# A change to a kernel

A Trainium2 kernel in Tile for eight cores. Each change is traced through the code before it is run; then its result is given, and at the end why.

## The inputs

From the reference program:

~~~python
kernel_name = 'mk_seq_preln_d1_jaxref_r4_521079'
_drawn_inputs = setup_float32
def setup_float32(seed: int=0):
    np.random.seed(seed)
    _w = jnp.asarray
    def _L0_attn_setup():
        import jax, jax.numpy as jnp
        import numpy as np
        import math
        HIDDEN = 256
        HEADS = 16
        HEAD_DIM = HIDDEN // HEADS
        MAX_POS = 512
        BATCH = 2
        SEQ = 512
        key = jax.random.key(0)
        ks = jax.random.split(key, 8)
        s = 0.02
        return {'hidden_states': jax.random.normal(ks[0], (BATCH, SEQ, HIDDEN), jnp.float32), 'Wq': jax.random.normal(ks[1], (HIDDEN, HIDDEN), jnp.float32) * s, 'bq': jnp.zeros((HIDDEN,), jnp.float32), 'Wk': jax.random.normal(ks[2], (HIDDEN, HIDDEN), jnp.float32) * s, 'bk': jnp.zeros((HIDDEN,), jnp.float32), 'Wv': jax.random.normal(ks[3], (HIDDEN, HIDDEN), jnp.float32) * s, 'bv': jnp.zeros((HIDDEN,), jnp.float32), 'dist_emb': jax.random.normal(ks[4], (2 * MAX_POS - 1, HEAD_DIM), jnp.float32) * s}
    _L0_attn_in = _L0_attn_setup()
    def _L0_ffn_setup():
        import jax, jax.numpy as jnp
        import numpy as np
        TOP_K = 2
        key = jax.random.key(0)
        ks = jax.random.split(key, 7)
        B, L, D, H, E, S = (2, 512, 256, 128, 16, 512)
        s = lambda fan_in: (1.0 / np.sqrt(fan_in)).astype(np.float32)
        return {'x': jax.random.normal(ks[0], (B, L, D), jnp.float32), 'gate_w': jax.random.normal(ks[1], (E, D), jnp.float32) * s(D), 'w1': jax.random.normal(ks[2], (E, H, D), jnp.float32) * s(D), 'w2': jax.random.normal(ks[3], (E, D, H), jnp.float32) * s(H), 'sfc1': jax.random.normal(ks[4], (S, D), jnp.float32) * s(D), 'sfc2': jax.random.normal(ks[5], (S, D), jnp.float32) * s(D), 'sfc3': jax.random.normal(ks[6], (D, S), jnp.float32) * s(S)}
    _L0_ffn_in = _L0_ffn_setup()
    _d = {'L0_attn_hidden_states': _L0_attn_in['hidden_states'], 'L0_attn_Wq': _L0_attn_in['Wq'], 'L0_attn_bq': _L0_attn_in['bq'], 'L0_attn_Wk': _L0_attn_in['Wk'], 'L0_attn_bk': _L0_attn_in['bk'], 'L0_attn_Wv': _L0_attn_in['Wv'], 'L0_attn_bv': _L0_attn_in['bv'], 'L0_attn_dist_emb': _L0_attn_in['dist_emb'], 'L0_ffn_gate_w': _L0_ffn_in['gate_w'], 'L0_ffn_w1': _L0_ffn_in['w1'], 'L0_ffn_w2': _L0_ffn_in['w2'], 'L0_ffn_sfc1': _L0_ffn_in['sfc1'], 'L0_ffn_sfc2': _L0_ffn_in['sfc2'], 'L0_ffn_sfc3': _L0_ffn_in['sfc3']}
    _x0 = _d['L0_attn_hidden_states']
    _d['L0_attn_hidden_states'] = jax.random.normal(jax.random.fold_in(jax.random.key(0), 1), (8, 1024, 256), dtype=_x0.dtype)
    del _x0
    return _d
def setup_float32(seed=0):
    import zlib
    import numpy as np
    out = dict(_drawn_inputs(seed))
    spreads = {'L0_attn_bq': (0.0, 0.8), 'L0_attn_bk': (0.0, 0.8), 'L0_attn_bv': (0.0, 0.1)}
    factors = {'L0_attn_Wq': 3.877, 'L0_attn_Wk': 3.768, 'L0_attn_dist_emb': 8.0}
    for name, (base, spread) in spreads.items():
        noise = np.random.default_rng([zlib.crc32(name.encode()), seed]).standard_normal(out[name].shape)
        drawn = base * np.exp(spread * noise) if base else spread * noise
        out[name] = jnp.asarray(drawn.astype(out[name].dtype))
    for name, factor in factors.items():
        out[name] = (out[name] * factor).astype(out[name].dtype)
    return out
def setup_inputs():
    return {k: jnp.asarray(v).astype(jnp.bfloat16) for k, v in setup_float32(0).items()}
~~~

## The kernel

This version passes the check below. Parts that the changes do not touch are left out, as marked.

~~~python
import concourse.bass as bass
from concourse import mybir
BF = mybir.dt.bfloat16
F32 = mybir.dt.float32
F16 = mybir.dt.float16
A = mybir.AluOpType
AF = mybir.ActivationFunctionType
EPS = 1e-5
def input_shard_spec():
    return {"L0_attn_hidden_states": (("core_a", "core_b", "hbm"), None, None)}
def affine_band(nc, t, n, width, pattern_step):
    nc.gpsimd.memset(t, 1.0)
    nc.gpsimd.affine_select(out=t, in_=t, compare_op=A.is_ge, fill=0.0, base=0,
                            pattern=[[-width, n]], channel_multiplier=1)
    nc.gpsimd.affine_select(out=t, in_=t, compare_op=A.is_ge, fill=0.0, base=width - 1,
                            pattern=[[width, n]], channel_multiplier=-1)
def layernorm(nc, pool, dst, src, n):
    st = pool.tile([128, n, 6], F32, name="ln_st")
    mv = pool.tile([128, n, 2], F32, name="ln_mv")
    rs = pool.tile([128, n], F32, name="ln_rs")
    for i in range(n):
        nc.vector.bn_stats(st[:, i, :], src[:, i, :])
        nc.vector.bn_aggr(mv[:, i, :], st[:, i, :])
    ve = pool.tile([128, 2, n], F32, name="ln_ve")
    nc.gpsimd.memset(ve[:, 1, :], -0.5)
    nc.vector.tensor_scalar(ve[:, 0, :], mv[:, :, 1], EPS, None, op0=A.add)
    nc.gpsimd.tensor_tensor(rs[:], ve[:, 0, :], ve[:, 1, :], op=A.pow)
    for i in range(n):
        nc.vector.tensor_scalar(dst[:, i, :], src[:, i, :], mv[:, i, 0:1], rs[:, i:i + 1],
                                op0=A.subtract, op1=A.mult)
KE_MAX = 60.0
SUM_MIN = 1e-3
SUM_MAX = 1e26
def guarded_attention(tc, ident, mask, T1, T2, KM1, QTr, QT, KT, V, x_d, x2):
    nc = tc.nc
    def mm(o, l, r, start=True, stop=True):
        nc.tensor.matmul(o, l, r, start=start, stop=stop, skip_group_check=True)
    with tc.sbuf_pool(name="ga", bufs=1) as wp, tc.psum_pool(name="gps", bufs=1) as ps:
        with tc.For_i(0, 8) as i:
            qr = wp.tile([128, 16, 16], BF, name="qr")
            nc.vector.tensor_copy(qr[:], QTr[:, bass.ds(i * 16, 16), :])
            qt = wp.tile([128, 2, 128], BF, name="qt")
            nc.vector.tensor_copy(qt[:], QT[:, :, bass.ds(i * 128, 128)])
            t2 = wp.tile([128, 1144], BF, name="t2")
            nc.vector.tensor_copy(t2[:], T2[:, bass.ds(i * 128, 1144)])
            t1 = wp.tile([128, 1144], BF, name="t1")
            nc.vector.tensor_copy(t1[:], T1[:, bass.ds(896 - i * 128, 1144)])
            a = wp.tile([128, 16, 8, 16], BF, name="ga_q1")
            b = wp.tile([128, 2, 8, 128], BF, name="ga_q2")
# ... lines 50 to 52 left out
            sc = wp.tile([128, 8, 16, 128], F32, name="sc")
            for kb in range(8):
                for g in range(4):
                    kt = ps.tile([128, 4, 128], F32, name="gkt", bufs=2)
# ... lines 57 to 60 left out
                    sg = wp.tile([128, 4, 128], F32, name="gsg", bufs=2)
# ... lines 62 to 65 left out
                for g in range(4):
                    st = ps.tile([128, 512], F32, name="gst", bufs=2)
# ... lines 68 to 78 left out
            mx = wp.tile([128, 2048], F32, name="mx")
# ... lines 80 to 83 left out
            ma = wp.tile([128, 2048], BF, name="ma")
            nc.gpsimd.partition_all_reduce(ma[:], mx[:], 128, bass.bass_isa.ReduceOp.max)
            acc = ps.tile([128, 512], F32, name="gacc")
            for kb in range(8):
                s_v = sc[:, kb, :, :].rearrange("k h q -> k (h q)")
                nc.vector.tensor_tensor(s_v, s_v, ma[:], op=A.subtract)
                pr = wp.tile([128, 16, 128], BF, name="gp")
# ... lines 91 to 94 left out
            rc = wp.tile([128, 16], F32, name="grc")
            nc.vector.reciprocal(rc[:], av[:, :, 16])
            cx = wp.tile([128, 16, 16], F32, name="gcx")
            nc.vector.tensor_tensor(cx[:], av[:, :, 0:16], rc[:].unsqueeze(2).broadcast_to([128, 16, 16]), op=A.mult)
            xb = wp.tile([128, 1, 256], BF, name="gxb")
# ... lines 100 to 102 left out
def kernel(tc, ins, outs):
    nc = tc.nc
    x_d = ins["L0_attn_hidden_states"][0]
    out_d = outs[0]
    def mm(o, l, r, start=True, stop=True):
        nc.tensor.matmul(o, l, r, start=start, stop=stop, skip_group_check=True)
    with tc.sbuf_pool(name="const", bufs=1) as cp, tc.tile_pool(name="dr", bufs=1, space=bass.MemoryType.DRAM) as dpool:
        ident = cp.tile([128, 128], BF, name="ident")
        anti = cp.tile([128, 128], BF, name="anti")
        mask = cp.tile([128, 8], F32, name="mask")
        ones = cp.tile([1, 128], BF, name="ones")
        onef = cp.tile([128, 1], F32, name="onef")
        iota = cp.tile([128, 16], F32, name="iota")
        x2 = cp.tile([128, 8, 256], F32, name="x2")
        xT = cp.tile([128, 2, 1024], BF, name="xT")
        w1T = cp.tile([128, 2, 2048], BF, name="w1T")
        w2T = cp.tile([128, 1, 4096], BF, name="w2T")
        s1T = cp.tile([128, 2, 512], BF, name="s1T")
        s2T = cp.tile([128, 2, 512], BF, name="s2T")
        s3T = cp.tile([128, 4, 256], BF, name="s3T")
        gwT = cp.tile([128, 2, 16], BF, name="gwT")
        gd = dpool.tile([16, 1024], BF, name="gd")
        class Prep:
            def __init__(self, pool, blk):
                self.pool, self.blk = pool, blk
            def t(self, shape, dt, name):
                return self.pool.tile(shape, dt, name="pr_" + name, tag="pr_" + name, bufs=2)
            def norm_a(self):
                st = self.t([128, 6], F32, "st")
                nc.vector.bn_stats(st[:], x2[:, self.blk, :])
                self.mv = self.t([128, 2], F32, "mv")
                nc.vector.bn_aggr(self.mv[:], st[:])
            def norm_b(self):
                ve = self.t([128, 2], F32, "ve")
                nc.gpsimd.memset(ve[:, 1:2], -0.5)
                nc.vector.tensor_scalar(ve[:, 0:1], self.mv[:, 1:2], EPS, None, op0=A.add)
                self.rs = self.t([128, 1], F32, "rs")
                nc.gpsimd.tensor_tensor(self.rs[:], ve[:, 0:1], ve[:, 1:2], op=A.pow)
            def norm(self):
                self.norm_a()
                self.norm_b()
            def norm2(self):
                blk, mv, rs = self.blk, self.mv, self.rs
                xn = self.t([128, 256], BF, "xn")
                nc.vector.tensor_scalar(xn[:], x2[:, blk, :], mv[:, 0:1], rs[:], op0=A.subtract, op1=A.mult)
                self.xn = xn
            def turn(self):
                blk = self.blk
                nc.sync.dma_start_transpose(out=xT[:, :, blk * 128:(blk + 1) * 128], in_=self.xn[:])
            def logits(self, dst, fresh):
                blk = self.blk
                self.lg = dst
                for c in range(2):
                    mm(dst, xT[:, c, blk * 128:(blk + 1) * 128], gwT[:, c, :], start=(fresh and c == 0), stop=(c == 1))
            def gate_steps(self):
# ... lines 158 to 166 left out
                def a():
                    nc.gpsimd.memset(ds[:, 16:32], 0.0)
                    nc.vector.tensor_copy(lg[:], self.lg)
                    nc.vector.max(m8[:], lg[:])
                def b():
                    nc.vector.max_index(ix[:], m8[:], lg[:])
                    nc.vector.tensor_copy(xf[:], ix[:, 0:2])
                    nc.vector.tensor_tensor(w[:, 2:3], m8[:, 0:1], m8[:, 1:2], op=A.subtract)
                def c():
                    nc.scalar.activation(w[:, 3:4], w[:, 2:3], AF.Tanh, scale=0.5)
                def d():
                    nc.vector.tensor_scalar(w[:, 0:1], w[:, 3:4], 0.5, 0.5, op0=A.mult, op1=A.add)
                    nc.vector.tensor_scalar(w[:, 1:2], w[:, 3:4], -0.5, 0.5, op0=A.mult, op1=A.add)
                def e():
                    for k in range(2):
                        nc.vector.tensor_scalar(g2[:, k, :], iota[:], xf[:, k:k + 1], w[:, k:k + 1], op0=A.is_equal, op1=A.mult)
                def f():
                    nc.vector.tensor_tensor(ds[:, 0:16], g2[:, 0, :], g2[:, 1, :], op=A.add)
                def g():
                    for k in range(4):
                        nc.vector.transpose(dt[:, 32 * k:32 * k + 32], ds[32 * k:32 * k + 32, :])
                    nc.gpsimd.dma_start(out=gd[:, blk * 128:(blk + 1) * 128], in_=dt[0:16, :])
                return [a, b, c, d, e, f, g]
            def gates(self):
                for step in self.gate_steps():
                    step()
        with tc.sbuf_pool(name="att", bufs=1) as ap:
            T1 = ap.tile([128, 2048], BF, name="T1")
            T2 = ap.tile([128, 2048], BF, name="T2")
            KM1 = ap.tile([128, 128, 8, 16], BF, name="KM1")
            QTr = ap.tile([128, 128, 16], BF, name="QTr")
            QT = ap.tile([128, 2, 1024], BF, name="QT")
            KT = ap.tile([128, 2, 1024], BF, name="KT")
            V = ap.tile([128, 8, 16, 17], BF, name="V")
            KTr = ap.tile([128, 128, 16], BF, name="KTr")
            B2n = ap.tile([128, 16, 16], BF, name="B2n")
            bnd = ap.tile([128, 2], F32, name="bnd")
            okk = ap.tile([1, 1], F32, name="okk")
            den = ap.tile([128, 8, 16], F32, name="den")
            flag = ap.tile([1, 1], mybir.dt.int32, name="flag")
            with tc.sbuf_pool(name="attw", bufs=1) as wp, \
                    tc.psum_pool(name="psS", bufs=2) as psS, tc.psum_pool(name="psK", bufs=2) as psK, \
                    tc.psum_pool(name="psA", bufs=1) as psA:
                def slot(shape, name, dt=BF):
                    return wp.tile(shape, dt, name=name, tag="eKE", bufs=6)
                def bank2(shape, name, dt=F32):
                    return psS.tile(shape, dt, name=name, tag="st")
                def bank1(shape, name, k, dt=F32):
                    return psA.tile(shape, dt, name=name, tag=f"acc{k % 2}")
                WT = wp.tile([128, 3, 2, 256], BF, name="WT", tag="QM1", bufs=3)
                bias = wp.tile([1, 3, 256], BF, name="bias", tag="QM2", bufs=3)
                xx = slot([128, 2, 8, 256], "xx")
                x_sb, xn = xx[:, 0], xx[:, 1]
                for g in range(2):
                    nc.sync.dma_start(out=x_sb[:, 4 * g:4 * g + 4, :], in_=x_d.rearrange("(p j) c -> p j c", j=8)[:, 4 * g:4 * g + 4, :])
                E_d = ins["L0_attn_dist_emb"]
                nc.scalar.dma_start(out=B2n[:, 0:4, :], in_=E_d[511:1023, :].rearrange("(m p) d -> p m d", p=128))
                nc.scalar.dma_start(out=B2n[:, 4:11, :], in_=E_d[0:896, :].rearrange("(m p) d -> p m d", p=128))
                nc.scalar.dma_start(out=B2n[:, 12:16, :], in_=E_d[1022:1023, :].unsqueeze(1).broadcast_to([128, 4, 16]))
                nc.scalar.dma_start(out=B2n[:, 11, :], in_=E_d[1022:1023, :].broadcast_to([128, 16]))
                nc.scalar.dma_start(out=B2n[0:127, 11, :], in_=E_d[896:1023, :])
                for i in (1, 0, 2):
                    nc.gpsimd.dma_start(out=bias[:, i, :], in_=ins["L0_attn_b" + "qkv"[i]][:].unsqueeze(0))
                for i in (1, 0, 2):
                    nc.sync.dma_start_transpose(out=WT[:, i, :, :], in_=ins["L0_attn_W" + "qkv"[i]][:, :])
                nc.gpsimd.memset(ident[:], 0.0)
                nc.gpsimd.affine_select(out=ident[:], in_=ident[:], compare_op=A.not_equal, fill=1.0,
                                        base=0, pattern=[[-1, 128]], channel_multiplier=1)
                nc.gpsimd.memset(anti[:], 0.0)
                nc.gpsimd.affine_select(out=anti[:], in_=anti[:], compare_op=A.not_equal, fill=1.0,
                                        base=-127, pattern=[[1, 128]], channel_multiplier=1)
                affine_band(nc, mask[:], 8, 16, 0)
                nc.vector.memset(ones[:], 1.0)
                nc.vector.memset(onef[:], 1.0)
                nc.gpsimd.iota(iota[:], pattern=[[1, 16]], base=0, channel_multiplier=0, allow_small_or_imprecise_dtypes=True)
                BB = slot([16, 2, 2048], "BB")
                def table(rev):
                    for m4 in range(4):
                        tb = bank1([16, 512], "tb", m4)
                        for i in range(4):
                            m = 4 * m4 + i
                            mm(tb[:, i * 128:(i + 1) * 128], B2n[:, 15 - m if rev else m, :], anti[:] if rev else ident[:])
                        nc.scalar.copy(BB[:, int(rev), m4 * 512:(m4 + 1) * 512], tb[:])
                    for j in range(8):
                        if rev:
                            nc.gpsimd.dma_start(out=T1[16 * j:16 * j + 16, 0:2040], in_=BB[:, 1, 8 - j:8 - j + 2040])
                        else:
                            nc.sync.dma_start(out=T2[16 * j:16 * j + 16, 0:2040], in_=BB[:, 0, 7 - j:7 - j + 2040])
                table(False)
                layernorm(nc, wp, xn, x_sb, 8)
                xnT = slot([128, 2, 1024], "xnT")[:]
                xnTj = xnT.rearrange("h c (p j) -> h c j p", j=8)
                for c in range(2):
                    for g in range(2):
                        tp = bank1([128, 4, 128], "tp", g, BF)
                        for j in range(4):
                            nc.tensor.transpose(tp[:, j, :], xn[:, 4 * g + j, c * 128:(c + 1) * 128], ident[:])
                        if c == 0:
                            nc.vector.tensor_copy(xnTj[:, c, 4 * g:4 * g + 4, :], tp[:])
                        else:
                            nc.scalar.copy(xnTj[:, c, 4 * g:4 * g + 4, :], tp[:])
                QKn = slot([128, 2, 16, 8, 16], "QKn")
                def natural(i):
                    for g in range(2):
                        q = bank2([128, 4, 256], "nat")
                        for j in range(4):
                            mm(q[:, j, :], ones[0:1, 0:128], bias[:, i, :], start=(j % 2 == 0), stop=False)
                            for c in range(2):
                                mm(q[:, j, :], xnTj[:, c, 4 * g + j, :], WT[:, i, c, :], start=False, stop=(c == 1))
                        dst = QKn[:, i, :, 4 * g:4 * g + 4, :]
                        src = q[:].rearrange("p j (h d) -> p h j d", d=16)
                        if g == 0:
                            nc.scalar.copy(dst, src)
                        else:
                            nc.vector.tensor_copy(dst, src)
                def byrow(i, dst):
                    for h8 in range(2):
                        tp = bank2([128, 8, 128], "tp", BF)
                        for h in range(8):
                            nc.tensor.transpose(tp[:, h, :], QKn[:, i, h8 * 8 + h, :, :].rearrange("p j d -> p (j d)"), ident[:])
                        if h8 == 0:
                            nc.scalar.copy(dst[:, :, 0:8], tp[:].rearrange("r h p -> r p h"))
                        else:
                            nc.vector.tensor_copy(dst[:, :, 8:16], tp[:].rearrange("r h p -> r p h"))
                def km_mask(k0, k1):
                    for j in range(8):
                        nc.vector.tensor_scalar(KM1[:, 16 * k0:16 * k1, j, :], KTr[:, 16 * k0:16 * k1, :], mask[:, j:j + 1], None, op0=A.mult)
                qm1, qm2 = {}, {}
                def prep_jobs(s, both=True):
                    def q1(j):
                        if j == 0:
                            qm1[s] = wp.tile([128, 16, 8, 16], BF, name="QM1", tag="QM1", bufs=3)
                        nc.vector.tensor_scalar(qm1[s][:, :, j, :], QTr[:, 16 * s:16 * s + 16, :], mask[:, j:j + 1], None, op0=A.mult)
                    def q2(j):
                        if j == 0:
                            qm2[s] = wp.tile([128, 2, 8, 128], BF, name="QM2", tag="QM2", bufs=3)
                        o, i = qm2[s][:, :, j, :], QT[:, :, 128 * s:128 * s + 128]
                        if both:
                            nc.scalar.mul(o, i, mask[:, j:j + 1])
                        else:
                            nc.vector.tensor_scalar(o, i, mask[:, j:j + 1], None, op0=A.mult)
                    if both:
                        return [lambda j=j: q1(j) for j in range(8)], [lambda j=j: q2(j) for j in range(8)]
                    return [lambda f=f, j=j: f(j) for f in (q1, q2) for j in range(8)]
                def prep_q1(s):
                    for f in prep_jobs(s, False)[:8]:
                        f()
                def prep_q2(s):
                    for f in prep_jobs(s, False)[8:]:
                        f()
                natural(1)
                byrow(1, KTr)
                km_mask(0, 1)
                natural(0)
                table(True)
                def transposed(i, dst, sc, co, hf, k):
                    q = bank1([128, 512], "qt", k)
                    mm(q[:], bias[:, i, co * 128:(co + 1) * 128], ones[0:1, 0:1].broadcast_to([1, 512]), start=True, stop=False)
                    for c in range(2):
                        mm(q[:], WT[:, i, c, co * 128:(co + 1) * 128], xnT[:, c, hf * 512:(hf + 1) * 512], start=False, stop=(c == 1))
                    if k == 0:
                        nc.scalar.mul(dst[:, co, hf * 512:(hf + 1) * 512], q[:], sc)
                    else:
                        nc.vector.tensor_scalar(dst[:, co, hf * 512:(hf + 1) * 512], q[:], sc, None, op0=A.mult)
                def values(kb2):
                    q = bank1([128, 2, 256], "v", kb2)
                    for kk in range(2):
                        kb = 2 * kb2 + kk
                        mm(q[:, kk, :], ones[0:1, 0:128], bias[:, 2, :], start=(kk == 0), stop=False)
                        for c in range(2):
                            mm(q[:, kk, :], xnT[:, c, kb * 128:(kb + 1) * 128], WT[:, 2, c, :], start=False, stop=(c == 1))
                    src = q[:].rearrange("p k (h d) -> p k h d", d=16)
                    if kb2 % 2 == 0:
                        nc.scalar.copy(V[:, 2 * kb2:2 * kb2 + 2, :, 0:16], src)
                    else:
                        nc.vector.tensor_copy(V[:, 2 * kb2:2 * kb2 + 2, :, 0:16], src)
                eKE = {}
                def summed(c, kb):
                    return kb % 2 == 1 and (c, kb) not in ((0, 1), (3, 7))
                def ke_half(c, kb, u, hh):
                    g = summed(c, kb)
                    dt = F16 if g else BF
                    if u == 0 and hh == 0:
                        eKE[c, kb] = slot([128, 16, 256], "eKE", dt)
                    dst = eKE[c, kb]
                    kt = psK.tile([128, 2, 256], F32, name="kt")
                    for i in range(2):
                        p = 16 * kb + 4 * u + 2 * hh + i
                        x0 = 256 * c + 1016 - 8 * p
                        mm(kt[:, i, :], KM1[:, p, :, :].rearrange("r j h -> r (j h)"), T2[:, x0:x0 + 256])
                    sg = wp.tile([128, 2, 256], dt, name="sg", tag="sg", bufs=10)
                    if g and hh == 1 and u % 2 == 1:
                        nc.scalar.copy(sg[:], kt[:])
                    elif g:
                        nc.vector.tensor_copy(sg[:], kt[:])
                    else:
                        nc.scalar.activation(sg[:], kt[:], AF.Exp)
                    for i in range(2):
                        pl = 4 * u + 2 * hh + i
                        eng = nc.sync if i % 2 == 0 else nc.gpsimd
                        eng.dma_start(out=dst[8 * pl:8 * pl + 8, :, :].rearrange("k h q -> k (h q)"), in_=sg[:, i, :])
                def ke_pair(n, hh):
                    c, m, u = units[n]
                    ke_half(c, 2 * m, u, hh)
                    ke_half(c, 2 * m + 1, u, hh)
                acc = {}
                pt = {}
                def s_unit(c, kb, u):
                    sub, ul = u // 2, u % 2
                    st = psS.tile([128, 2, 512], F32, name="st")
                    for b in range(2):
                        bank = st[:, b, :].rearrange("k (h p j) -> k h p j", h=16, j=8)
                        for pp_ in range(4):
                            pl = 8 * u + 4 * b + pp_
                            p = 32 * c + pl
                            x0 = 1016 - 8 * p + 128 * kb
                            mm(bank[:, :, pp_, :], T1[:, x0:x0 + 128],
                               qm1[2 * c + sub][:, pl - 16 * sub, :, :].rearrange("r j h -> r h j"), start=(pp_ == 0), stop=False)
                        for cc in range(2):
                            ql = 64 * u + 32 * b
                            mm(st[:, b, cc * 256:(cc + 1) * 256], KT[:, cc, kb * 128:(kb + 1) * 128],
                               qm2[2 * c + sub][:, cc, :, ql - 128 * sub:ql - 128 * sub + 32], start=False, stop=(cc == 1))
                    s_v = st[:].rearrange("k b (h q) -> k b h q", h=16)
                    def views():
                        if ul == 0:
                            pt[c, kb, sub] = wp.tile([128, 16, 128], BF, name="p", tag="p", bufs=4)
                        return (pt[c, kb, sub][:, :, 64 * ul:64 * ul + 64].rearrange("k h (b q) -> k b h q", b=2),
                                eKE[c, kb][:, :, 64 * u:64 * u + 64].rearrange("k h (b q) -> k b h q", b=2))
                    if summed(c, kb):
                        def first():
                            e_v = eKE[c, kb][:, :, 64 * u:64 * u + 64].rearrange("k h (b q) -> k b h q", b=2)
                            nc.vector.tensor_tensor(s_v, s_v, e_v, op=A.add)
                        def second():
                            p_v, e_v = views()
                            nc.scalar.activation(p_v, s_v, AF.Exp)
                    else:
                        eS = wp.tile([128, 2, 16, 32], BF, name="eS", tag="eS", bufs=2)
                        def first():
                            nc.scalar.activation(eS[:].rearrange("k b h q -> k (b h q)"), st[:].rearrange("k b n -> k (b n)"), AF.Exp)
                        def second():
                            p_v, e_v = views()
                            nc.vector.tensor_tensor(p_v, eS[:], e_v, op=A.mult)
                    return first, second
                def pv(n, c, kb, sub):
                    if kb == 0:
                        acc[c, sub] = psA.tile([128, 512], F32, name=f"acc{sub}", tag=f"acc{sub}")
                    for h in range(16):
                        mm(acc[c, sub][:, h * 17:(h + 1) * 17], pt[c, kb, sub][:, h, :], V[:, kb, h, :],
                           start=(kb == 0 and h == 0), stop=(kb == 7))
                    if kb == 7:
                        finish(n + 1, c, sub)
                later = []
                def finish(n, c, sub):
                    blk = 2 * c + sub
                    av = acc[c, sub][:, 0:272].rearrange("q (h e) -> q h e", e=17)
                    rc = wp.tile([128, 16], F32, name="rc", tag="rc", bufs=2)
                    cx = wp.tile([128, 16, 16], F32, name="cx", tag="cx", bufs=2)
                    pr = Prep(wp, blk)
                    def a():
                        nc.vector.tensor_copy(den[:, blk, :], av[:, :, 16])
                        if blk == 7:
                            check_sums()
                        nc.vector.reciprocal(rc[:], av[:, :, 16])
                    def b():
                        nc.vector.tensor_tensor(cx[:], av[:, :, 0:16], rc[:].unsqueeze(2).broadcast_to([128, 16, 16]), op=A.mult)
                    def d():
                        nc.vector.tensor_tensor(x2[:, blk, :], cx[:].rearrange("q h d -> q (h d)"), xb[blk][:], op=A.add)
                    t = 2 * n
                    steps = [(t, a), (t + 1, b), (t + 2, d)]
                    if c < 3:
                        steps += [(t + 3, pr.norm_a), (t + 4, pr.norm_b), (t + 6, pr.norm2), (t + 8, pr.turn),
                                  (t + 15, lambda: pr.logits(acc[c + 1, sub][:, 272:288], False))]
                        for k, at in enumerate((16, 17, 19, 20, 21, 22, 23)):
                            steps.append((t + at, lambda k=k: pr.gs[k]()))
                        steps.append((t + 15.5, lambda: setattr(pr, "gs", pr.gate_steps())))
                    later.extend(steps)
                def check_sums():
                    lo = wp.tile([128, 8, 16], F32, name="lo")
                    nc.vector.tensor_scalar(lo[:], den[:], SUM_MIN, None, op0=A.is_ge)
                    nc.vector.scalar_tensor_tensor(lo[:], den[:], SUM_MAX, lo[:], op0=A.is_le, op1=A.mult)
                    ok = wp.tile([128, 1], F32, name="ok")
                    nc.vector.tensor_reduce(ok[:], lo[:], axis=mybir.AxisListType.XY, op=A.min)
                    cnt = psS.tile([1, 1], F32, name="cnt", tag="st")
                    mm(cnt[:], ok[:], onef[:])
                    nc.vector.tensor_scalar(flag[:], cnt[:], okk[:], 127.5, op0=A.mult, op1=A.is_lt)
                def ke_bound(t0):
                    ab = wp.tile([128, 16, 16], F32, name="ab")
                    sse = wp.tile([128, 16], F32, name="sse")
                    sk = wp.tile([128, 3, 4], F32, name="sk")
                    mx = wp.tile([1, 2], F32, name="bmx")
                    X = mybir.AxisListType.X
                    steps = [lambda: nc.vector.scalar_tensor_tensor(ab[:], B2n[:], -1.0, B2n[:], op0=A.mult, op1=A.max),
                             lambda: nc.vector.tensor_reduce(sse[:], ab[:], axis=X, op=A.add),
                             lambda: nc.vector.tensor_reduce(bnd[:, 1:2], sse[:], axis=X, op=A.max)]
                    for g in range(4):
                        kg = KTr[:, 32 * g:32 * g + 32, :].rearrange("r p h -> r (p h)")
                        steps.append(lambda g=g, kg=kg: nc.vector.tensor_reduce(sk[:, 0, g:g + 1], kg, axis=X, op=A.max))
                        steps.append(lambda g=g, kg=kg: nc.vector.tensor_reduce(sk[:, 1, g:g + 1], kg, axis=X, op=A.min))
                    steps += [lambda: nc.vector.tensor_scalar(sk[:, 2, :], sk[:, 1, :], -1.0, None, op0=A.mult),
                              lambda: nc.vector.tensor_tensor(sk[:, 0, :], sk[:, 0, :], sk[:, 2, :], op=A.max),
                              lambda: nc.vector.tensor_reduce(bnd[:, 0:1], sk[:, 0, :], axis=X, op=A.max)]
                    for k in range(2):
                        pad = wp.tile([128, 32], F32, name="bpad", bufs=2)
                        row = wp.tile([32, 128], F32, name="brow")
                        nc.gpsimd.memset(pad[:], 0.0)
                        steps.append(lambda k=k, pad=pad: nc.vector.tensor_copy(pad[:, 0:1], bnd[:, k:k + 1]))
                        def turn(pad=pad, row=row):
                            for g in range(4):
                                nc.vector.transpose(row[:, 32 * g:32 * g + 32], pad[32 * g:32 * g + 32, :])
                        steps.append(turn)
                        steps.append(lambda k=k, row=row: nc.vector.tensor_reduce(mx[:, k:k + 1], row[0:1, :], axis=X, op=A.max))
                    steps += [lambda: nc.vector.tensor_tensor(okk[:], mx[:, 0:1], mx[:, 1:2], op=A.mult),
                              lambda: nc.vector.tensor_scalar(okk[:], okk[:], KE_MAX, None, op0=A.is_le)]
                    for k, f in enumerate(steps):
                        later.append((t0 + k, f))
                units = [(c, m, u) for c in range(4) for m in range(4) for u in range(4)]
                LEAD = 6
                xb = {}
                with tc.manual_schedule(engines={mybir.EngineType.PE, mybir.EngineType.Activation, mybir.EngineType.SP, mybir.EngineType.DVE}):
                    nc.gpsimd.memset(V[:], 1.0)
                    ke_half(0, 0, 0, 0)
                    ke_half(0, 0, 0, 1)
                    byrow(0, QTr)
                    km_mask(1, 2)
                    ke_half(0, 0, 1, 0)
                    ke_half(0, 0, 1, 1)
                    prep_q1(0)
                    transposed(0, QT, 1.0, 0, 0, 0)
                    transposed(0, QT, 1.0, 1, 0, 1)
                    ke_half(0, 0, 2, 0)
                    ke_half(0, 0, 2, 1)
                    ke_half(0, 0, 3, 0)
                    ke_half(0, 0, 3, 1)
                    transposed(1, KT, 0.25, 0, 0, 0)
                    transposed(1, KT, 0.25, 1, 0, 1)
                    prep_q2(0)
                    for u in range(4):
                        ke_half(0, 1, u, 0)
                        ke_half(0, 1, u, 1)
                    km_mask(2, 4)
                    values(0)
                    values(1)
                    for n in (4, 5):
                        ke_pair(n, 0)
                        ke_pair(n, 1)
                    prep_q1(1)
                    prep_q2(1)
                    extra = [lambda: (values(2), values(3), km_mask(4, 6)),
                             lambda: (transposed(1, KT, 0.25, 0, 1, 0), transposed(1, KT, 0.25, 1, 1, 1),
                                      transposed(0, QT, 1.0, 0, 1, 0), transposed(0, QT, 1.0, 1, 1, 1)),
                             lambda: km_mask(6, 8)]
                    pend = []
                    wl = [(gwT[:], ins["L0_ffn_gate_w"][:, :]), (s1T[:], ins["L0_ffn_sfc1"][:, :]),
                          (s2T[:], ins["L0_ffn_sfc2"][:, :]), (s3T[:], ins["L0_ffn_sfc3"][:, :])]
                    for e in range(0, 16, 4):
                        wl.append((w1T[:, :, e * 128:(e + 4) * 128], ins["L0_ffn_w1"][e:e + 4, :, :].rearrange("e h d -> (e h) d")))
                        wl.append((w2T[:, :, e * 256:(e + 4) * 256], ins["L0_ffn_w2"][e:e + 4, :, :].rearrange("e d h -> (e d) h")))
                    def run_later(n):
                        later.sort(key=lambda e: e[0])
                        while later and later[0][0] <= n:
                            later.pop(0)[1]()
                    before = []
                    jobs1, jobs2 = [], []
                    for n, (c, m, u) in enumerate(units):
                        it = 4 * m + u
                        more = n + LEAD < len(units)
                        if more:
                            ke_pair(n + LEAD, 0)
                        for f in before:
                            f()
                        run_later(2 * n + 1)
                        if c < 3 and it == 4:
                            jobs1, jobs2 = prep_jobs(2 * c + 2)
                        if c < 3 and it == 14:
                            jobs1, jobs2 = prep_jobs(2 * c + 3)
                        k1 = 2 * (it % 2) if 4 <= it < 14 else 4 * (it % 2)
                        k2 = 2 * (1 - it % 2) if 4 <= it < 14 else 3 - 2 * (it % 2)
                        for f in jobs1[:k1]:
                            f()
                        jobs1 = jobs1[k1:]
                        f1, f2 = s_unit(c, 2 * m, u)
                        if more:
                            ke_pair(n + LEAD, 1)
                        f1()
                        g1, g2 = s_unit(c, 2 * m + 1, u)
                        g1()
                        before = [g2, f2]
                        if u % 2 == 1:
                            pend += [(n + 1, c, 2 * m, u // 2), (n + 2, c, 2 * m + 1, u // 2)]
                        while pend and pend[0][0] <= n:
                            pv(n, *pend.pop(0)[1:])
                        if extra:
                            extra.pop(0)()
                        for f in jobs2[:k2]:
                            f()
                        jobs2 = jobs2[k2:]
                        if it == 10:
                            for sub in range(2):
                                b = 2 * c + sub
                                xb[b] = wp.tile([128, 256], BF, name="xb", tag="xb", bufs=4)
                                nc.sync.dma_start(out=xb[b][:], in_=x_d[b * 128:(b + 1) * 128, :])
                        if n == 8:
                            ke_bound(17)
                        if n >= 8 and n % 2 == 0 and wl:
                            o, w = wl.pop(0)
                            nc.sync.dma_start_transpose(out=o, in_=w)
                    for f in before:
                        f()
                    while pend:
                        run_later(2 * n + 3)
                        pv(n, *pend.pop(0)[1:])
                    run_later(10 ** 6)
            unsafe = nc.values_load(flag[0:1, 0:1], min_val=0, max_val=1)
            with tc.If(unsafe == 1):
                guarded_attention(tc, ident, mask, T1, T2, KM1, QTr, QT, KT, V, x_d, x2)
                with tc.sbuf_pool(name="gprep", bufs=1) as gp, tc.psum_pool(name="gprep_ps", bufs=2) as gps:
                    for blk in range(6):
# ... lines 584 to 587 left out
                        lg = gps.tile([128, 16], F32, name="glg")
                        pr.logits(lg[:], True)
                        pr.gates()
        with tc.sbuf_pool(name="ffn", bufs=1) as fp, tc.psum_pool(name="fps", bufs=1) as ps:
            pieces = [(0, 512), (512, 384), (896, 128)]
            Gs = [fp.tile([128, 16, n], BF, name=f"G{t0}") for t0, n in pieces]
            def load_gates(i):
                t0, n = pieces[i]
                for e4 in range(4):
                    nc.sync.dma_start(out=Gs[i][:, 4 * e4:4 * e4 + 4, :],
                                      in_=gd[4 * e4:4 * e4 + 4, t0:t0 + n].unsqueeze(0).broadcast_to([128, 4, n]))
            load_gates(0)
            every = [fp.tile([128, 8, n * 2], BF, name=f"every{t0}") for t0, n in pieces]
            with tc.collective(replica_groups=[list(range(8))], shared_outs=[e[:] for e in every], sems=3) as cc:
                for i, (t0, n) in enumerate(pieces):
                    nt = n // 128
                    ts = slice(t0, t0 + n)
                    G = Gs[i]
                    ys = [ps.tile([128, 2, 256], F32, name=f"y{k}", tag=f"y{k}", bufs=2 - k) for k in range((nt + 1) // 2)]
                    def down(first, last, v, w):
                        for t4 in range(nt):
                            mm(ys[t4 // 2][:, t4 % 2, :], v[:, t4 * 128:(t4 + 1) * 128], w,
                               start=(first and t4 % 2 == 0), stop=last)
                    def up(wt, s, tag, bufs):
                        a = ps.tile([128, n], F32, name=tag, tag=tag, bufs=bufs)
                        for c in range(2):
                            mm(a[:], wt[:, c, s * 128:(s + 1) * 128], xT[:, c, ts], start=(c == 0), stop=(c == 1))
                        return a
                    def silu(a):
                        u = fp.tile([128, n], BF, name="u", tag="u", bufs=4)
                        nc.scalar.activation(u[:], a[:], AF.Silu)
                        return u
                    pend = []
                    for s in range(20):
                        if i == 0 and s == 4:
                            for blk in (6, 7):
# ... lines 624 to 626 left out
                                tp = ps.tile([128, 2, 128], BF, name="tp", tag="hB")
# ... lines 628 to 630 left out
                                lg = ps.tile([128, 16], F32, name="lg", tag="hB")
# ... lines 632 to 635 left out
                        if s < 4:
                            u = silu(up(s1T, s, "hA", 4))
                            b = up(s2T, s, "hB", 1)
                            v = fp.tile([128, n], BF, name="v", tag="v", bufs=4)
                            nc.vector.tensor_tensor(v[:], u[:], b[:], op=A.mult)
                            w = s3T[:, s, :]
                        else:
                            e = s - 4
                            u = silu(up(w1T, e, "hA", 4))
                            v = fp.tile([128, n], BF, name="v", tag="v", bufs=4)
# ... lines 646 to 652 left out
                    yo = fp.tile([128, nt, 256], BF, name=f"yo{t0}")
# ... lines 654 to 664 left out
~~~

## The check

Each version is built for the chip and then run in the instruction-level simulator with its race detector on. The run must end, and the outputs must be finite and agree with the reference within bounds. A version can fail by a data race, a semaphore race, a deadlock, NaN or inf, wrong values, a read of memory that it has not written, or a refusal by the build. The simulator fills memory that was never written with NaN and refuses most reads of bytes that still belong to an earlier tile. Tile gives a tile its slot at its first write; tiles of one tag take their slots in the order in which the code first writes them, while other ready work may be reordered; a deadlock over slots is found when the kernel is built.

## Change 1, to the kernel above

~~~diff
--- before.py
+++ after.py
@@ -225,10 +225,14 @@
                 nc.scalar.dma_start(out=B2n[:, 12:16, :], in_=E_d[1022:1023, :].unsqueeze(1).broadcast_to([128, 4, 16]))
                 nc.scalar.dma_start(out=B2n[:, 11, :], in_=E_d[1022:1023, :].broadcast_to([128, 16]))
                 nc.scalar.dma_start(out=B2n[0:127, 11, :], in_=E_d[896:1023, :])
+                bcol = wp.tile([128, 2, 2], BF, name="bcol")
+                bcf = wp.tile([128, 2, 2], F32, name="bcf")
                 for i in (1, 0, 2):
                     nc.gpsimd.dma_start(out=bias[:, i, :], in_=ins["L0_attn_b" + "qkv"[i]][:].unsqueeze(0))
                 for i in (1, 0, 2):
                     nc.sync.dma_start_transpose(out=WT[:, i, :, :], in_=ins["L0_attn_W" + "qkv"[i]][:, :])
+                for i in (0, 1):
+                    nc.gpsimd.dma_start(out=bcol[:, i, :], in_=ins["L0_attn_b" + "qk"[i]][:].rearrange("(c p) -> p c", p=128))
                 nc.gpsimd.memset(ident[:], 0.0)
                 nc.gpsimd.affine_select(out=ident[:], in_=ident[:], compare_op=A.not_equal, fill=1.0,
                                         base=0, pattern=[[-1, 128]], channel_multiplier=1)
@@ -254,6 +258,8 @@
                             nc.sync.dma_start(out=T2[16 * j:16 * j + 16, 0:2040], in_=BB[:, 0, 7 - j:7 - j + 2040])
                 table(False)
                 layernorm(nc, wp, xn, x_sb, 8)
+                for i in range(2):
+                    nc.vector.tensor_scalar(bcf[:, i, :], bcol[:, i, :], (1.0, 0.25)[i], None, op0=A.mult)
                 xnT = slot([128, 2, 1024], "xnT")[:]
                 xnTj = xnT.rearrange("h c (p j) -> h c j p", j=8)
                 for c in range(2):
@@ -266,8 +272,8 @@
                         else:
                             nc.scalar.copy(xnTj[:, c, 4 * g:4 * g + 4, :], tp[:])
                 QKn = slot([128, 2, 16, 8, 16], "QKn")
-                def natural(i):
-                    for g in range(2):
+                def natural(i, gs=(0, 1)):
+                    for g in gs:
                         q = bank2([128, 4, 256], "nat")
                         for j in range(4):
                             mm(q[:, j, :], ones[0:1, 0:128], bias[:, i, :], start=(j % 2 == 0), stop=False)
@@ -292,7 +298,7 @@
                     for j in range(8):
                         nc.vector.tensor_scalar(KM1[:, 16 * k0:16 * k1, j, :], KTr[:, 16 * k0:16 * k1, :], mask[:, j:j + 1], None, op0=A.mult)
                 qm1, qm2 = {}, {}
-                def prep_jobs(s, both=True):
+                def prep_jobs(s, act=range(8)):
                     def q1(j):
                         if j == 0:
                             qm1[s] = wp.tile([128, 16, 8, 16], BF, name="QM1", tag="QM1", bufs=3)
@@ -301,33 +307,35 @@
                         if j == 0:
                             qm2[s] = wp.tile([128, 2, 8, 128], BF, name="QM2", tag="QM2", bufs=3)
                         o, i = qm2[s][:, :, j, :], QT[:, :, 128 * s:128 * s + 128]
-                        if both:
+                        if j in act:
                             nc.scalar.mul(o, i, mask[:, j:j + 1])
                         else:
                             nc.vector.tensor_scalar(o, i, mask[:, j:j + 1], None, op0=A.mult)
-                    if both:
-                        return [lambda j=j: q1(j) for j in range(8)], [lambda j=j: q2(j) for j in range(8)]
-                    return [lambda f=f, j=j: f(j) for f in (q1, q2) for j in range(8)]
+                    return [lambda j=j: q1(j) for j in range(8)], [lambda j=j: q2(j) for j in range(8)]
                 def prep_q1(s):
-                    for f in prep_jobs(s, False)[:8]:
+                    for f in prep_jobs(s, ())[0]:
                         f()
                 def prep_q2(s):
-                    for f in prep_jobs(s, False)[8:]:
+                    for f in prep_jobs(s, (0, 2, 4))[1]:
                         f()
                 natural(1)
                 byrow(1, KTr)
                 km_mask(0, 1)
-                natural(0)
                 table(True)
-                def transposed(i, dst, sc, co, hf, k):
-                    q = bank1([128, 512], "qt", k)
-                    mm(q[:], bias[:, i, co * 128:(co + 1) * 128], ones[0:1, 0:1].broadcast_to([1, 512]), start=True, stop=False)
+                def transposed(i, dst, sc, co, hf, k, q=None):
+                    if q is None:
+                        q = bank1([128, 512], "qt", k)[:]
                     for c in range(2):
-                        mm(q[:], WT[:, i, c, co * 128:(co + 1) * 128], xnT[:, c, hf * 512:(hf + 1) * 512], start=False, stop=(c == 1))
+                        mm(q, WT[:, i, c, co * 128:(co + 1) * 128], xnT[:, c, hf * 512:(hf + 1) * 512], start=(c == 0), stop=(c == 1))
+                    o = dst[:, co, hf * 512:(hf + 1) * 512]
                     if k == 0:
-                        nc.scalar.mul(dst[:, co, hf * 512:(hf + 1) * 512], q[:], sc)
+                        nc.scalar.activation(o, q, AF.Identity, bias=bcf[:, i, co:co + 1], scale=sc)
                     else:
-                        nc.vector.tensor_scalar(dst[:, co, hf * 512:(hf + 1) * 512], q[:], sc, None, op0=A.mult)
+                        nc.vector.tensor_scalar(o, q, sc, bcf[:, i, co:co + 1], op0=A.mult, op1=A.add)
+                def transposed_pair(i, dst, sc, hf):
+                    q = bank2([128, 2, 512], "qt2")
+                    for co in range(2):
+                        transposed(i, dst, sc, co, hf, co, q[:, co, :])
                 def values(kb2):
                     q = bank1([128, 2, 256], "v", kb2)
                     for kk in range(2):
@@ -478,43 +486,42 @@
                     steps += [lambda: nc.vector.tensor_tensor(okk[:], mx[:, 0:1], mx[:, 1:2], op=A.mult),
                               lambda: nc.vector.tensor_scalar(okk[:], okk[:], KE_MAX, None, op0=A.is_le)]
                     for k, f in enumerate(steps):
-                        later.append((t0 + k, f))
+                        later.append((t0 + k // 3, f))
                 units = [(c, m, u) for c in range(4) for m in range(4) for u in range(4)]
                 LEAD = 6
                 xb = {}
                 with tc.manual_schedule(engines={mybir.EngineType.PE, mybir.EngineType.Activation, mybir.EngineType.SP, mybir.EngineType.DVE}):
                     nc.gpsimd.memset(V[:], 1.0)
-                    ke_half(0, 0, 0, 0)
-                    ke_half(0, 0, 0, 1)
+                    def ke(kb, u):
+                        ke_half(0, kb, u, 0)
+                        ke_half(0, kb, u, 1)
+                    ke(0, 0)
+                    natural(0, (0,))
+                    km_mask(1, 2)
+                    natural(0, (1,))
+                    ke(0, 1)
                     byrow(0, QTr)
-                    km_mask(1, 2)
-                    ke_half(0, 0, 1, 0)
-                    ke_half(0, 0, 1, 1)
-                    prep_q1(0)
+                    ke(0, 2)
                     transposed(0, QT, 1.0, 0, 0, 0)
                     transposed(0, QT, 1.0, 1, 0, 1)
-                    ke_half(0, 0, 2, 0)
-                    ke_half(0, 0, 2, 1)
-                    ke_half(0, 0, 3, 0)
-                    ke_half(0, 0, 3, 1)
+                    ke(0, 3)
+                    prep_q1(0)
                     transposed(1, KT, 0.25, 0, 0, 0)
                     transposed(1, KT, 0.25, 1, 0, 1)
+                    ke(1, 0)
+                    ke(1, 1)
                     prep_q2(0)
-                    for u in range(4):
-                        ke_half(0, 1, u, 0)
-                        ke_half(0, 1, u, 1)
+                    values(0)
+                    ke(1, 2)
+                    ke(1, 3)
                     km_mask(2, 4)
-                    values(0)
-                    values(1)
-                    for n in (4, 5):
-                        ke_pair(n, 0)
-                        ke_pair(n, 1)
-                    prep_q1(1)
-                    prep_q2(1)
-                    extra = [lambda: (values(2), values(3), km_mask(4, 6)),
-                             lambda: (transposed(1, KT, 0.25, 0, 1, 0), transposed(1, KT, 0.25, 1, 1, 1),
-                                      transposed(0, QT, 1.0, 0, 1, 0), transposed(0, QT, 1.0, 1, 1, 1)),
-                             lambda: km_mask(6, 8)]
+                    q11, q21 = prep_jobs(1, (0, 2, 4, 6))
+                    extra = {0: [lambda: values(1), lambda: values(2), *q11, *q21[:4]],
+                             1: [lambda: values(3), *q21[4:], lambda: km_mask(4, 6)],
+                             3: [lambda: km_mask(6, 7)], 4: [lambda: km_mask(7, 8)],
+                             5: [lambda: transposed_pair(1, KT, 0.25, 1)],
+                             17: [lambda: transposed_pair(0, QT, 1.0, 1)]}
+                    todo = iter(range(4, 64))
                     pend = []
                     wl = [(gwT[:], ins["L0_ffn_gate_w"][:, :]), (s1T[:], ins["L0_ffn_sfc1"][:, :]),
                           (s2T[:], ins["L0_ffn_sfc2"][:, :]), (s3T[:], ins["L0_ffn_sfc3"][:, :])]
@@ -529,9 +536,10 @@
                     jobs1, jobs2 = [], []
                     for n, (c, m, u) in enumerate(units):
                         it = 4 * m + u
-                        more = n + LEAD < len(units)
+                        nk = next(todo, None)
+                        more = nk is not None
                         if more:
-                            ke_pair(n + LEAD, 0)
+                            ke_pair(nk, 0)
                         for f in before:
                             f()
                         run_later(2 * n + 1)
@@ -546,7 +554,7 @@
                         jobs1 = jobs1[k1:]
                         f1, f2 = s_unit(c, 2 * m, u)
                         if more:
-                            ke_pair(n + LEAD, 1)
+                            ke_pair(nk, 1)
                         f1()
                         g1, g2 = s_unit(c, 2 * m + 1, u)
                         g1()
@@ -555,8 +563,12 @@
                             pend += [(n + 1, c, 2 * m, u // 2), (n + 2, c, 2 * m + 1, u // 2)]
                         while pend and pend[0][0] <= n:
                             pv(n, *pend.pop(0)[1:])
-                        if extra:
-                            extra.pop(0)()
+                        for f in extra.get(n, []):
+                            f()
+                        if n in (1, 2):
+                            k = next(todo)
+                            ke_pair(k, 0)
+                            ke_pair(k, 1)
                         for f in jobs2[:k2]:
                             f()
                         jobs2 = jobs2[k2:]
@@ -565,8 +577,8 @@
                                 b = 2 * c + sub
                                 xb[b] = wp.tile([128, 256], BF, name="xb", tag="xb", bufs=4)
                                 nc.sync.dma_start(out=xb[b][:], in_=x_d[b * 128:(b + 1) * 128, :])
-                        if n == 8:
-                            ke_bound(17)
+                        if n == 56:
+                            ke_bound(115)
                         if n >= 8 and n % 2 == 0 and wl:
                             o, w = wl.pop(0)
                             nc.sync.dma_start_transpose(out=o, in_=w)
~~~

### Trace

1. Hunks in order.
 - h1: `bcol` (BF) and `bcf` (F32), both [128,2,2], are added, with two gpsimd DMAs into `bcol`.
 - h2: a vector scaling of `bcol` into `bcf`.
 - h3: `natural(i, gs)` can run in halves.
 - h4: `prep_jobs(s, act)` picks the engine per j. `natural(0)` moves into the schedule. `transposed` takes its bias from `bcf` at evacuation. `transposed_pair` uses a tag "st" tile from `bank2`.
 - h5: `later` steps are packed three to a tick.
 - h6: the prologue is reordered. `extra` becomes a dict keyed by n, with `transposed_pair` at 5 and 17. `todo` replaces n + LEAD.
 - h7-h9: `nk` comes from `todo`, with extra draws at n = 1 and 2.
 - h10: `ke_bound` moves to n = 56.

2. Bias operands. Is `bcol` written before its read? For i in (0,1) the DMA fills `bcol[:, i, :]` from a (c p) -> p c view, so [p, c] holds bias[128c+p]. Both c columns are covered, and `tensor_scalar(bcf[:, i, :], bcol[:, i, :], ...)` then reads the same tile, an access Tile orders. The source's last dim is strided, which the Trainium skill says lowers to one descriptor per element: slow, 256 small descriptors per bias. `bcf[:, i, co:co+1]` is [128,1] F32 in SBUF, legal as an ACTIVATE bias and as a vector scalar. K gets 0.25·(WX) + 0.25·b, equal to the old scaled sum. Dropping the bias matmul moves the start to `start=(c == 0)`, so each group still opens with a start. Values are sound.

3. `natural(0, (0,))` then `natural(0, (1,))`, then `byrow(0, QTr)`. Both j halves of `QKn[:, 0]` are written before the transposes read them. `km_mask(1, 2)` precedes `ke(0, 1)`? `ke(0, u)` uses p = 4u.. below 16, covered by `km_mask(0, 1)`; `ke(1, u)` uses p 16..31, covered. Closed.

4. `todo` starts at 4. n=0 draws 4; n=1 draws 5 and 6; n=2 draws 7 and 8; n=3 draws 9; from there nk = n+6, so unit 63 is drawn at n=57. Unit 8 (kb 4,5) reads KM1 p 64..95, written by `km_mask(4, 6)` in `extra[1]`, one trip earlier. Unit 12 (kb 6,7) is drawn at n=6, after `km_mask(6,7)` and `(7,8)` at 3 and 4. The prologue covers kb 0,1, so units 0..3 are done. Closed by `extra`.

5. KT's second half is written at n=5 and first read for kb=4 at n=8. QT's second half is written at n=17; s=4 preparation begins from `prep_jobs(2*c+2)` at c=1, it=4, n=20. Both precede their reads. V blocks: `values(3)` runs at n=1, and the first `pv` is at n=2. Closed.

6. PSUM for `transposed_pair`: [128,2,512] F32 is 4 KiB, the size of `st`. At the end of n=5, kb=3 is summed, so its `st` waits for g2 in trip 6, while kb=2's `st` is freed by f1's activation into eS. One of two "st" slots is therefore available for `qt2`, and it is evacuated at once. No cycle here by itself.

7. What do the late calls at n=5 and n=17 keep alive? `transposed` reads `WT[:, i, c, ...]` and `xnT`. WT is declared `tag="QM1", bufs=3`. Before the change its last reader was in the second `extra` entry, at n=1. Now it is the PE matmul of `transposed_pair(0, QT, 1.0, 1)` at n=17.

8. Run the QM1 slots by hand. First write order: WT (weight DMA), qm1[0] (`prep_q1(0)`), qm1[1] (`*q11` in `extra[0]`). All three slots are taken. The fourth tile is qm1[2]: at n=4, `c < 3 and it == 4` calls `prep_jobs(2)`. k1 at it=4 is 2*(0)=0, and at it=5 it is 2*1=2, so at n=5 `for f in jobs1[:k1]` runs q1(0), a `nc.vector.tensor_scalar` that is the first write of qm1[2].

9. Which slot can be free for that write?
 - WT: its remaining readers are the PE matmuls at n=5 (issued later in that same trip) and n=17.
 - qm1[0]: read by `s_unit` for c=0 with u 0 or 1, last at m=3, u=1, n=13.
 - qm1[1]: u 2 or 3, last at n=15.
 None is released by work preceding the write.

10. Can the vector engine go past the write? `tc.manual_schedule(engines={... DVE})` holds PE, Activation, SP and DVE to the written order, so vector work of n=5 and later stands behind qm1[2]. Can PE nevertheless reach n=13 alone? At n=5, kb=3 is summed: `nc.vector.tensor_tensor(s_v, s_v, e_v, op=A.add)` is vector work written after jobs1, and the exp in `second` needs it before that "st" slot frees. kb=2's slot frees through the activation, but `qt2` takes it, and its co=1 half is evacuated by `nc.vector.tensor_scalar`, also blocked. With both "st" slots held, PE stops at the next `s_unit`, at n=6. It never reaches n=13 or n=17.

11. The loop: qm1[2]'s first write waits for a QM1 slot; the slot waits for PE at n=13 or later; PE waits for the "st" slots; these wait for vector instructions behind qm1[2]'s write. Even without the PSUM stop, the WT release at n=17 comes after `s_unit` at n=16, which reads qm1[2] itself. The cycle does not depend on timing.

12. The companion tag QM2: `bias` is last read by `values(3)` at n=1, since `transposed` no longer uses it. qm2[2] follows at n=4 (k2 = 2), so that slot is free. Closed.

13. Tag eKE, bufs 6: xnT is also held to n=17. At n=2, eKE 0..3 of c=0 are live, xnT takes a fifth, eKE[0,4] the sixth, and eKE[0,5] must wait for eKE[0,0], read until f2 of unit 3 in trip 4. Pending sg tiles until then: three in trip 2, four in trip 3, two in trip 4, nine of ten. That is tight but by this count not a cycle; it adds stalls only.

14. `ke_bound(115)`: about 24 steps at three per tick end near 115+8, below 2*63+1 = 127, and `okk` is produced before blk 7's `check_sums`. The left-out part of `gate_steps` is not needed for this finding.

15. Weighing: values, masks and bias operands hold. The certain fault is the four tiles on three QM1 slots, because WT stays in use up to n=17 while qm1[2] is first written at n=5 in fixed order. It should show when the build resolves slots, before any simulated value. A refusal of the strided `bcol` load is only a remote alternative. The forecast is a deadlock over slots.

Verdict before the run: it deadlocks (chance of passing: 4 in 100).

### Result

The version deadlocked.

~~~text
concourse.bass_interp.DeadlockException: Deadlock detected!
Tile pr_ve_3503 (needed by I-3504, InstMemset from kernel.py::137) is waiting for a slot of tag 'pr_ve' (without tag= or offset=, a tile's tag is its name) of pool 'attw' (bufs=2); all of that tag's slots are held by pr_ve_2140, pr_ve_2310.
Tile pr_ds_4005 (needed by I-4007, InstMemset from kernel.py::168) is waiting for a slot of tag 'pr_ds' (without tag= or offset=, a tile's tag is its name) of pool 'attw' (bufs=2); all of that tag's slots are held by pr_ds_2645, pr_ds_2821.
Tile QM1_1077 (needed by I-1078, InstTensorScalarPtr from kernel.py::305) is waiting for a slot of tag 'QM1' (without tag= or offset=, a tile's tag is its name) of pool 'attw' (bufs=3); all of that tag's slots are held by QM1_480, QM1_655, WT_142.
Tile st_1164 (needed by I-1165, InstMatmult from kernel.py::108) is waiting for a slot of tag 'st' (without tag= or offset=, a tile's tag is its name) of pool 'psS' (bufs=2); all of that tag's slots are held by qt2_1139, st_1109.
If the tiles on a line above must be live at the same time, raise bufs= for their tag or give some of them another tag.
Core 0, ins I-1079, InstTensorScalarPtr from kernel.py::305 deadlocked waiting for instruction I-1078, InstTensorScalarPtr from kernel.py::305 to start in instruction I-1079
Core 0, ins I-1122, InstTensorTensor from kernel.py::406 deadlocked waiting for instruction I-1079, InstTensorScalarPtr from kernel.py::305 to start in instruction I-1122
Core 0, ins I-1145, InstTensorScalarPtr from kernel.py::334 deadlocked waiting for instruction I-1122, InstTensorTensor from kernel.py::406 to start in instruction I-1145
Core 0, ins I-1159, InstTensorCopy from kernel.py::369 deadlocked waiting for instruction I-1145, InstTensorScalarPtr from kernel.py::334 to start in instruction I-1159
Core 0, ins I-1160, InstDMACopy from kernel.py::375 deadlocked waiting for instruction I-1159, InstTensorCopy from kernel.py::369 to complete in instruction I-1160
[cut]
~~~

## Trying a fix

Steps 8 to 11 found it: QM1_1077 (I-1078, line 305) is qm1[2]; its three slots are held by WT_142, QM1_480 and QM1_655, and st_1164 waits behind qt2_1139 and st_1109. A repair must finish both pairs, WT's last readers, before trip 5; another slot would cost SBUF.

~~~diff
--- before.py
+++ after.py
@@ -519,7 +519,6 @@
                     extra = {0: [lambda: values(1), lambda: values(2), *q11, *q21[:4]],
                              1: [lambda: values(3), *q21[4:], lambda: km_mask(4, 6)],
-                             3: [lambda: km_mask(6, 7)], 4: [lambda: km_mask(7, 8)],
-                             5: [lambda: transposed_pair(1, KT, 0.25, 1)],
-                             17: [lambda: transposed_pair(0, QT, 1.0, 1)]}
+                             3: [lambda: km_mask(6, 7), lambda: transposed_pair(1, KT, 0.25, 1)],
+                             4: [lambda: km_mask(7, 8), lambda: transposed_pair(0, QT, 1.0, 1)]}
                     todo = iter(range(4, 64))
                     pend = []
~~~

WT's last matmuls now come at the end of trip 4, and `q1(0)` first writes qm1[2] in trip 5. In trip 4 `f1` frees one "st" slot for `qt2`. The xnT slot also frees early enough for eKE. No space is added. The risk left is tag sg: nine of ten tiles may wait while eKE[0,5] awaits eKE[0,0], which trip 4 releases. A value or race fault that the deadlock hid is the other risk. Chance of passing: 85 in 100.

The patched version passed the check.

The run confirms that releasing `WT` before trip 5 cures the deadlock, and that no second fault fails this check; the patched version was not run on a chip. It does not test the nine-of-ten sg count by itself. "A repair must finish both pairs" is too strong: a tag of its own for `WT` would also break the cycle, if space allows. The patch gives up placing the pairs at n=5 and n=17.

## Why change 1 failed

A tile takes its slot at its first write and keeps it until its last use, and an in-order engine cannot pass a first write that has no free slot. The taking at the first write is stated with the check, the holding shows in the message's list of held slots, and the rest follows from `tc.manual_schedule`. Before the change, the last `WT` reads stood in the second entry of `extra`, at n=1, so its slot was free in time.

On a chip. The build stops while the instructions are being ordered, so no program exists and nothing reaches a chip.

The trace in hindsight. The forecast was right, and for the cause the message prints. Steps 8 to 11 decided it.

Step 6's "it is evacuated at once" is false for the co=1 half: that `nc.vector.tensor_scalar` waits, as step 10 itself corrects and I-1145 shows.

Step 11's "Even without the PSUM stop" argument is incomplete: by step 9, `qm1[0]` is last read at n=13, before n=16, which that argument leaves out; in step 10 the "st" stop is what keeps PE from n=13.

Step 14's "about 24 steps" is 22, ending at 115+7=122, still below 127.

Three slips do not touch the forecast. Step 1's hunk labels are off: what it lists as h4 spans the fourth and fifth hunks, and the packing it calls h5 stands in the sixth and concerns `ke_bound`'s steps alone. Step 4's p 64..95 is the whole of kb 4 and 5; unit 8 itself reads p 64..67 and 80..83. Step 13, and the try after it, let eKE[0,5] wait for eKE[0,0]; `before = [g2, f2]` runs `g2` first in trip 4, so eKE[0,1] is released just ahead of it, which leaves the count of nine as it is.

The doubt about the strided `bcol` load is settled for this check: the patched version keeps it. The pr_ve and pr_ds lines needed no mending of their own, since they are gone with the cycle.

To carry over. When a change moves a tile's last reads later in a fixed-order schedule, list every tile sharing its tag in first-write order, and check for each next first write on an in-order engine that a slot is free or is released by work that does not wait behind that write.
